# A change to a kernel

A Trainium2 kernel in raw Bass. Each change is traced through the code before it is run; then its result is given, and at the end why.

## The inputs

From the reference program:

~~~python
kernel_name = 'mk_xattn_ffn_d1_seqx_r4_17b2b6'
~~~

The reference program's inputs, by name, type and shape:

~~~text
x: float32 [1, 2048, 256]
ctx_1024: float32 [1, 1601, 256]
L0_xattn_w1: float32 [256, 1024]
L0_xattn_b1: float32 [1024]
L0_xattn_w2: float32 [1024, 256]
L0_xattn_b2: float32 [256]
L0_xattn_g1: float32 [256]
L0_xattn_beta1: float32 [256]
L0_xattn_g2: float32 [256]
L0_xattn_beta2: float32 [256]
L0_xattn_g3: float32 [256]
L0_xattn_beta3: float32 [256]
L0_ffn_wg: float32 [8, 256]
L0_ffn_w1: float32 [8, 512, 256]
L0_ffn_w3: float32 [8, 512, 256]
L0_ffn_w2: float32 [8, 256, 512]
~~~

## The kernel

This version passes the check below. Parts that the changes do not touch are left out, as marked.

~~~python
import numpy as np
import concourse.bass as bass
from concourse import mybir
from contextlib import ExitStack
F32, F16, U32, I32 = mybir.dt.float32, mybir.dt.float16, mybir.dt.uint32, mybir.dt.int32
ALU = mybir.AluOpType
ACT = mybir.ActivationFunctionType
X = mybir.AxisListType.X
P = 128
S, D = 2048, 256
L = 1601
DFF = 1024
NE, NI = 8, 512
TOP = 2
NT = S // P
KD = D // P
NZ = -(-L // P)
ZR = L - (NZ - 1) * P
KF = DFF // P
KI = NI // P
CH = 4 * P
TB = 4
NB = NT // TB
def full_tiles(blocks):
    return -(-(blocks * TB * TOP * P - NE * (P - 1)) // P)
PHASES = ((NB - 2, 0, full_tiles(NB - 2)),
          (NB - 1, full_tiles(NB - 2), full_tiles(NB - 1)),
          (NB, full_tiles(NB - 1), (TOP * S + NE * (P - 1)) // P))
EPS = 1e-5
WS = 64.0
SM = float(D) ** -0.5
MASKED = -60000.0
GS = 1024.0
SELF_SHIFT = -6.0
NP = KD * 2 + KI * D // CH
NJ = (TOP * S + NE * (P - 1)) // P
BL = NT
# ... lines 38 to 44 stand in the diff
def xattn_ffn_moe(nc, x, z, zT, w1, w2, wgT, we, b1, rows, out):
    with ExitStack() as ctx:
        def sb(name, shape, dt=F32):
            return ctx.enter_context(nc.sbuf_tensor(name, shape, dt))
        def sem(name):
            return ctx.enter_context(nc.semaphore(name))
        hrow = nc.dram_tensor("hrow", (S + SPARE * P, 2 * D), F16, kind="Internal").ap()
        ident = sb("ident", [P, P])
        ident16 = sb("ident16", [P, P], F16)
        mask = sb("mask", [P, P], F16)
        tri = sb("tri", [P, P], F16)
        ones = sb("ones", [P, P], F16)
        expo = sb("expo", [P, TB])
        bridge = sb("bridge", [P, 3])
        gap = sb("gap", [P, NJ])
        iota8 = sb("iota8", [P, NE])
        ebase = sb("ebase", [P, NE])
        cuts = sb("cuts", [P, NT])
        cutf = sb("cutf", [P, NT])
        tri8 = sb("tri8", [P, NE, NE])
        jot = sb("jot", [P, NJ])
# ... lines 66 to 72 left out
        arena = sb("arena", [P, NE * NP * 2 * CH], F16)
        ew = arena[:].rearrange("p (n a c) -> p n a c", a=2, c=CH)
        NA = NE * NP * 2 * CH
# ... lines 76 to 81 left out
        FREE0 = -(-NT * (DV + D) // (2 * CH))
        FREE1 = z0 // (2 * CH)
# ... lines 84 to 96 left out
        def row_cols(q, a, c):
            at, w = c * 2 * CH + a * (CH if c < 3 else P), CW[c]
            return prow[:, q, at:at + w]
        def prob_t(q, a, m, r):
            c, k = m // 4, m % 4
            at = q * 2 * NT * P + c * 2 * CH + a * (CH if c < 3 else P) + k * P
            return ph[:r, at:at + P]
        def ybT(u, a, k):
            if u == NB - 1 and a:
                return ph[:, 4096 + k * CH:4096 + (k + 1) * CH]
            return prow[:, k, ROW:ROW + CH] if a else ph[:, k * 2 * NT * P + ROW:k * 2 * NT * P + ROW + CH]
# ... lines 108 to 153 left out
        def q_row(t):
            return stage[:, t % 2, CH:PW].bitcast(F16)[:, :2 * D]
        def inside(buf, at, shape, dt=F32):
            n = int(np.prod(shape[1:]))
            v = buf[:].rearrange("p a b -> p (a b)")[:, at:at + n].bitcast(dt)
# ... lines 159 to 161 left out
        def route(j, at, shape, dt=F32):
            if j == 0:
                return inside(u, at, shape, dt)
            n = int(np.prod(shape[1:]))
            names = " ".join("abc"[:len(shape) - 1])
            return turned[:, at:at + n].bitcast(dt).rearrange(
# ... lines 168 to 178 left out
        def q_home(q, at, shape):
            v = stage[:, q, CH + at:CH + at + int(np.prod(shape[1:]))]
# ... lines 181 to 190 left out
        before = inside(qst, 7 * NJ, [P, NJ], U32)
# ... lines 192 to 206 left out
        def hot_rows(j):
            at = j * TB * TOP * P if j < NB - 1 else 5120
            return ph[:, at:at + TB * TOP * P].rearrange("p (k r) -> p k r", r=P)
# ... lines 210 to 218 left out
        ps = [ctx.enter_context(nc.psum_tensor(f"ps{n}", [P, CH], F32)) for n in range(8)]
        C_CH = -(-L // CH)
        CW = [CH] * (C_CH - 1) + [L - CH * (C_CH - 1)]
        psT = ps[4:6]
        psO = ps[6:8]
        psQ = ps[2:4]
        acc = ps[4:8]
        p16 = probT[:, 1].rearrange("p a t c -> p (a t c)").rearrange("p (s a c) -> p s a c", s=4, a=2)
        names = """vec_in b1_in x_pair x_in0 x_in1 x_in2 x_in3 consts fill_made z_in0 z_in1 z_in2 z_in3 stage_in0 stage_in1 st_hi st_lo
# ... lines 228 to 233 left out
            m_stat m_agg m_var m_rstd m_h m_hhi m_hlo h_t h_tr h_cp h_half r_logit r_lg r_rk r_used r_dl r_exp r_val r_cho r_rank r_run
            h_out x1_out fill_out r_count r_tab r_next r_made r_listed r_list chain links_p
            e_x0 e_x1 e_x2 e_x3 e_a0 e_a1 e_a2 e_a3 e_xtr e_xcp e_up e_sil e_act e_ahi e_alo e_down e_y
# ... lines 237 to 254 left out
        for k in range(KD):
            for a in range(0, DFF, CH):
                pieces.append((w1[k * P:(k + 1) * P, a:a + CH], wide(CH), w1s[:, 0, k, a:a + CH],
                               w1s[:, 1, k, a:a + CH], WS))
# ... lines 259 to 262 left out
        def expert_piece(n):
            return (we[n, :, :] if isinstance(n, int) else we[bass.ds(n, 1), :, :].rearrange("a p c -> p (a c)"),
                    wide(CH), ew[:, n, 0, :], ew[:, n, 1, :], WS)
# ... lines 266 to 273 left out
        def wait(eng, name, n):
            eng.wait_ge(sm[name], n)
# ... lines 276 to 299 left out
        def step_from(i):
            return sum(STEP_PIECES[:i]) + sum(len(CHUNK_PIECES[u]) for t, u in FIRST.items() if t < i)
# ... lines 302 to 306 left out
        def split_chunk(fn, eng, u, f):
            for n, at in enumerate(CHUNK_PIECES[u]):
                if at == f:
                    split_cross(fn, eng, chunk_from(u) + n)
        G_FF = N_SELF + len(cross)
        in_zT = -(-(z0 + 2 * NZ * D) // (2 * CH))
# ... lines 313 to 320 left out
        def rest_place(m):
            n = PLACE_OF[m % PLACES]
            if n < 4:
                return prob[:, 0, n * CH:(n + 1) * CH], f"z_in{n}", 16 * (N_SELF // SLOTS + m // PLACES + 1)
            if n < 6:
                q = (G_FF + n) % 2
                return stage[:, q, :CH], f"stage_in{q}", 16 * ((G_FF - N_SELF + 1 - q) // 2 + 1)
            return prob[:, 1, (n - 6) * CH:(n - 5) * CH], f"x_in{n - 6}", 32
# ... lines 329 to 366 left out
        NG = len(GROUPS)
        LAG = 2
        LAST_OF = [max(n for n, (j, _) in enumerate(GROUPS) if j == b) for b in range(NB)]
        def width_of(parts):
            return sum((TB - t0) * P for _, t0, _ in parts)
        L0_TRANS = {2: 1, 5: 2, 12: 3}
        L0_STATS = {2: 2, 9: 3}
        L0_NORM = {3: 2, 10: 3}
        L0_LOS = {2: 1, 5: 2, 12: 3}
        L0_VLO = {2: 1, 6: 2, 13: 3}
        S_ROWS = {LAST_OF[j] + LAG: j for j in range(NB - 1)}
        S_NORM = {LAST_OF[j] + LAG + 2: j for j in range(NB - 1)}
        FILL_AT = 8
        Q_AT = LAST_OF[2] + 3
        C_EARLY_AT = NG - 3
        SELF_PIECES = {7: 1}
        SELF_PIECES.update({s: 1 + s % 2 for s in range(14, 22)})
        SELF_PIECES.update({s: 2 - s % 2 for s in range(25, 33)})
        SELF_PIECES.update({s: 1 for s in range(33, NG)})
        assert sum(SELF_PIECES.values()) == N_SELF
# ... lines 387 to 394 stand in the diff
            return ps[2 - 2 * k] if u == NB - 1 else psT[k]
        def pv_sum(i):
            return ps[3][:, D:2 * D] if i == NT - 1 else psO[i % 2][:, :D]
        def q_cols(t):
# ... lines 399 to 420 stand in the diff
        def x_bank(n):
            if n < 2:
                return ps[2 - 2 * n][:, D:].bitcast(F16)
            return psT[n % 2][:, D:].bitcast(F16)
        block = ctx.enter_context(nc.Block())
        def store_x1(sp, j, tiles):
            wait(sp, "n_x1", j + 1)
            for n in tiles:
                sp.dma_start(out[n * P:(n + 1) * P, :], y[:, n, :]).then_inc(sm["x1_out"], 16)
        def h_turn(sp, j):
            wait(sp, "m_hlo", j + 1)
            for n in range(2):
                sp.dma_start_transpose(hT[:, 2 * n:2 * n + 2].rearrange("p m a k c -> p (m a k) c"),
                                       hs[:, 2 * n:2 * n + 2].rearrange("p m a d -> p (m a d)")
                                       ).then_inc(sm["h_t"], 16)
        def store_h(sp, j):
            wait(sp, "m_hlo", j + 1)
            sp.dma_start(hrow[j * TB * P:(j + 1) * TB * P, :].rearrange("(m p) c -> p m c", p=P),
                         hs.rearrange("p m a d -> p m (a d)")).then_inc(sm["h_out"], 16)
        @block.sync
        def _(sp):
# ... lines 442 to 486 left out
            for i in range(NT - 1):
# ... lines 488 to 508 left out
                for j, at in enumerate(FIRST_OUT):
                    if i in (at, at + 1):
                        store_x1(sp, j, range(j * TB + 2 * (i - at), j * TB + 2 * (i - at) + 2))
            def act_turn(n):
# ... lines 513 to 515 left out
                wait(sp, "e_alo", n + 1)
# ... lines 517 to 523 left out
            for n in range(NJ):
# ... lines 525 to 528 left out
                if n == H_AT:
# ... lines 530 to 533 left out
        def _(pool):
# ... lines 535 to 631 left out
            def rstd_of(pre, j):
                wait(pool, pre + "var", j + 1)
                g.tensor_tensor(rstd4[:], veps4[:], expo[:], ALU.pow).then_inc(sm[pre + "rstd"], 1)
            def out_scaled(j):
                rstd_of("n_", j)
# ... lines 637 to 671 left out
            def h_norm(j):
                rstd_of("m_", j)
# ... lines 674 to 706 left out
            rstd_of("n_", 2)
# ... lines 708 to 712 left out
            def gather(n):
# ... lines 714 to 718 left out
                wait(pool, "r_list", p + 1)
# ... lines 720 to 737 left out
                    pool.wait_ge(sm[f"e_add{(n - 1) % RING}"], done)
                    if n % RING != 1:
                        pool.wait_ge(sm[f"e_add{(n - 2) % RING}"], done)
                    g.tensor_tensor(gap[:, n:n + 1], expo[:, 0:1], expo[:, 0:1], ALU.mult)
                wait(pool, "e_y", n + 1)
                g.indirect_dma_start(out[:rows_of(p), :], bass.IndirectOffsetOnAxis(ridx[:, n:n + 1], 0),
                                     ys[:, n % RING, :], None, compute_op=ALU.add
                                     ).then_inc(sm[f"e_add{n % RING}"], 16)
            gather(0)
            gather(1)
            rstd_of("m_", 2)
            gather(2)
            gather(3)
            gather(4)
            rstd_of("n_", NB - 1)
            gather(5)
            gates(2)
            weigh(2)
            issued = 6
            for n in range(NJ):
                for _ in range(MOST):
# ... lines 759 to 768 stand in the diff
            add(NJ - 1)
        @block.scalar
        def _(act_):
            a = nc.scalar
            def copy(o, i):
                return a.activation(o, i, ACT.Copy)
            def l0_his(b):
                for k in range(KD):
                    wait(act_, "l0_tr", KD * b + k + 1)
                    copy(yT[:, 0, k, b * TB:(b + 1) * TB, :],
                         ps[2 + k][:].rearrange("p (m t) -> p m t", m=TB)).then_inc(sm["l0_hi"], 1)
                copy(yvh[:, b * TB:(b + 1) * TB, :D], y[:, b * TB:(b + 1) * TB, :]).then_inc(sm["l0_vhi"], 1)
            def c_exps(t, c):
                q, w = t % 2, CW[c]
                act_.wait_ge(sm["c_bias"], t + 1)
                a.activation(row_cols(q, 0, c), ps[c][:, :w], ACT.Exp, bias=nbias[:, q, :], scale=SM)
                a.activation(ps[c][:, :w], ps[c][:, :w], ACT.Exp, bias=nbias[:, q, :], scale=SM,
                             accum_out=esum[:, q, c:c + 1]).then_inc(sm["c_exp"], 1)
            def q_hi(t):
                if t > 2:
                    wait(act_, "s_y", t // TB + 1)
# ... lines 790 to 795 left out
            def s_exps(s):
                w = width_of(GROUPS[s][1])
                wait(act_, "s_scores", s + 1)
                a.activation(p16[:, s % 4, 0, :w], ps[s % 2][:, :w], ACT.Exp, bias=shift[:], scale=SM).then_inc(sm["s_exp"], 1)
                a.activation(ps[s % 2][:, :w], ps[s % 2][:, :w], ACT.Exp, bias=shift[:], scale=SM).then_inc(sm["s_exp"], 1)
# ... lines 801 to 842 left out
            def h_hi(j):
                wait(act_, "m_h", TB * (j + 1))
                if j:
                    wait(act_, "h_out", 16 * j)
                copy(hs[:, :, 0, :], h4).then_inc(sm["m_hhi"], 1)
            def h_copy(j, n):
                wait(act_, "h_tr", 2 * (j - 2) + n + 1)
                copy(hT[:, 2 * n:2 * n + 2].rearrange("p m a k c -> p (m a k c)"),
                     h_bank(j, n)[:].bitcast(F16)).then_inc(sm["h_cp"], 1)
# ... lines 852 to 857 left out
            def ffn(u):
                for f in range(KF):
# ... lines 860 to 864 left out
                    if u == 1 and f == 2:
                        h_hi(0)
                    if u == NB - 1 and f == 2:
                        out_scaled(2)
                    if u > 1:
                        for m in REST_AT[u].get(f, ()):
# ... lines 871 to 882 left out
            h_hi(1)
# ... lines 884 to 893 left out
            def silu(n, q):
                act_.wait_ge(sm["e_up"], n + 1)
                a.activation(sil[:, q, :], ps[2 * q][:], ACT.Silu, scale=1.0 / WS).then_inc(sm["e_sil"], 1)
            def act_hi(n, s):
# ... lines 898 to 900 left out
                copy(arow[:, s, 0, :], ps[2 * (s % 2) + 1][:]).then_inc(sm["e_ahi"], 1)
            def e_step(n, s, nxt=True):
                silu(n, s % 2)
                if nxt:
                    x_copy(n + 1, 1 - s % 2)
                act_hi(n, s)
            def weighted(n, s):
                act_.wait_ge(sm["e_down"], n + 1)
                wait(act_, "r_list", [p for p in range(3) if n >= PHASES[p][1]][-1] + 1)
                if n < RING:
                    wait(act_, "x1_out", 16 * TB * (NB - 2))
                else:
                    act_.wait_ge(sm[f"e_add{s}"], 4 * (n - s))
                a.activation(ys[:, s, :], psO[s % 2][:, :D], ACT.Copy, scale=rgate[:, n:n + 1]).then_inc(sm["e_y"], 1)
            x_copy(0, 0)
            x_copy(1, 1)
            h_hi(2)
            silu(0, 0)
            x_copy(2, 0)
            act_hi(0, 0)
            silu(1, 1)
            h_copy(2, 0)
            act_hi(1, 1)
            x_copy(3, 1)
            h_copy(2, 1)
            for n in range(2, E_LOOP):
# ... lines 927 to 939 stand in the diff
            copy(actT[:, (NJ - 1) % RING, 0].rearrange("p k c -> p (k c)"),
                 last_bank(0)).then_inc(sm["e_lcp"], 1)
        @block.tensor
        def _(pe):
            t = nc.tensor
            def mm3(o, lhs, rhs, first, last):
                for n, (a, b) in enumerate(PARTS):
                    r = t.matmul(o, lhs(a), rhs(b), start=first and n == 0, stop=last and n == 2)
                return r
            def l0_trans(b):
                if b:
                    wait(pe, "l0_lo", KD * b)
                for m in range(TB):
                    wait(pe, "l0_nrm", TB * b + m + 1)
                    for k in range(KD):
                        r = t.transpose(ps[2 + k][:, m * P:(m + 1) * P], y[:, b * TB + m, k * P:(k + 1) * P], ident[:])
                        if m == TB - 1:
                            r.then_inc(sm["l0_tr"], 1)
            def q_trans(t):
                wait(pe, "s_y", t // TB + 1)
# ... lines 960 to 966 left out
            def c_scores(t_, cs, first=False):
# ... lines 968 to 972 left out
                for c in cs:
# ... lines 974 to 986 left out
                    for k in range(KD):
                        r = mm3(ps[c][:, :w], lambda a: qT[:, q, a, k, :],
                                lambda b: zTs[:, b, k, c * CH:c * CH + w], k == 0, k == KD - 1)
# ... lines 990 to 993 left out
            def first_scores():
                for n, (k, a, b) in enumerate(((0, 0, 0), (1, 0, 0), (0, 0, 1), (0, 1, 0), (1, 0, 1), (1, 1, 0))):
# ... lines 996 to 999 left out
                    t.matmul(ps[0][:], yT[:, a, k, 0, :], yT[:, b, k, 0:TB, :], start=n == 0, stop=False)
                t.matmul(ps[0][:, :P], ident16[:], mask[:], start=False, stop=True).then_inc(sm["s_scores"], 1)
            def s_scores(s):
# ... lines 1003 to 1006 left out
                for n, (kt, t0, at) in enumerate(parts):
                    o = ps[s % 2][:, at:at + (TB - t0) * P]
# ... lines 1009 to 1012 left out
                    if diag:
                        r = t.matmul(ps[s % 2][:, at:at + P], ident16[:], mask[:], start=False, stop=True)
                r.then_inc(sm["s_scores"], 1)
            def s_pv(s):
                j, parts = GROUPS[s]
                wait(pe, "s_lo", s + 1)
                for kt, t0, at in parts:
                    wait(pe, "l0_vlo", kt // TB + 1)
                    for m in range(t0, TB):
# ... lines 1022 to 1025 left out
                        hi = p16[:, s % 4, 0, at + (m - t0) * P:at + (m - t0 + 1) * P]
                        lo = p16[:, s % 4, 1, at + (m - t0) * P:at + (m - t0 + 1) * P]
# ... lines 1028 to 1058 left out
            def c_pv(i):
# ... lines 1060 to 1064 left out
                else:
                    pe.wait_ge(sm["c_lo"], C_CH * NT)
                    wait(pe, "r_lg", 2)
# ... lines 1068 to 1107 left out
            def down(u, f):
# ... lines 1109 to 1116 left out
                for m in range(TB):
                    r = mm3(ps[4 + m][:, :D], lambda a: hidT[:, a, g % 4, m * P:(m + 1) * P],
# ... lines 1119 to 1123 left out
            def h_trans(j, half):
                wait(pe, "m_hlo", j + 1)
                if j < NB - 1:
                    pe.wait_ge(sm["c_lo"], C_CH * NT)
                for m in range(2):
                    for a in range(2):
                        for k in range(KD):
                            c = (m * 2 * KD + a * KD + k) * P
                            r = t.transpose(h_bank(j, half)[:].bitcast(F16)[:, c:c + P],
                                            hs[:, 2 * half + m, a, k * P:(k + 1) * P], ident16[:])
                r.then_inc(sm["h_tr"], 1)
            def logits(j):
                if j < 2:
                    wait(pe, "h_t", 32 * (j + 1))
                    pe.wait_ge(sm["c_lo"], C_CH * (AFTER_OF[j + 1] + 2))
                else:
                    wait(pe, "h_cp", min(2 * (j - 1), 3))
                if j == NB - 1:
                    wait(pe, "h_half", 1)
                for m in range(TB):
                    for k in range(KD):
                        r = mm3(lg_cols(j)[:, m * NE:(m + 1) * NE], lambda a: hT[:, m, a, k, :],
                                lambda b: wgs[:, b, k, :], k == 0, k == KD - 1)
                r.then_inc(sm["r_logit"], 1)
            def ranks(j):
                wait(pe, "consts", 25)
                wait(pe, "r_cho", j + 1)
                if j:
                    wait(pe, "r_run", j)
                for m in range(TB):
                    n = j * TB + m
                    o = rk_cols(j)[:, m * NE:(m + 1) * NE]
                    r = t.matmul(o, tri[:], cho[:, n, :], start=True, stop=n == 0)
                    for b in range(m):
                        r = t.matmul(o, ones[:], cho[:, j * TB + b, :], start=False, stop=j == 0 and b == m - 1)
                    if j:
                        r = t.matmul(o, ones[:], run[:, j - 1, :], start=False, stop=True)
                r.then_inc(sm["r_rank"], 1)
            def counts(p):
                wait(pe, "r_run", PHASES[p][0])
                t.matmul(count_cols(p), ones[:], run[:, PHASES[p][0] - 1, :], start=True,
                         stop=True).then_inc(sm["r_count"], 1)
            def make_lists(p):
                wait(pe, "r_made", p + 1)
                n = TB * TOP
                for k in range(pairs_of(p)):
                    r = t.matmul(list_cols(p), hot_rows(k // n)[:, k % n, :],
                                 spread(p)[:, k].rearrange("p a n -> p (a n)"),
                                 start=k == 0, stop=k == pairs_of(p) - 1)
                r.then_inc(sm["r_listed"], 1)
            for i in range(NT - 2):
# ... lines 1175 to 1192 left out
                if u:
                    logits(u - 1)
# ... lines 1195 to 1201 left out
                if u:
                    ranks(u - 1)
# ... lines 1204 to 1212 left out
            logits(1)
# ... lines 1214 to 1219 left out
            ranks(1)
            counts(0)
# ... lines 1222 to 1248 left out
            def e_ups(n, q):
                at = expert[n]
                pe.wait_ge(sm["e_xcp"], n + 1)
                if not (isinstance(n, int) and n < 2):
                    pe.wait_ge(sm["e_alo"], n - 1)
                for h in range(2):
                    for k in range(KD):
                        r = mm3(ps[2 * q + h][:], lambda a: xT[:, q, a * KD + k, :],
                                lambda b: ew[:, at + (k * 2 + h), b, :], k == 0, k == KD - 1)
# ... lines 1258 to 1260 left out
            def e_downs(n, s):
                q = s % 2
                at = expert.pop(n)
# ... lines 1264 to 1269 left out
                for k in range(KI):
                    r = mm3(psO[q][:, :D], lambda a: actT[:, s, a, k, :],
                            lambda b: ew[:, at + (2 * KD + k // 2), b, (k % 2) * D:(k % 2 + 1) * D],
# ... lines 1273 to 1277 left out
            up(3, 6)
            make_lists(0)
            down(3, 4)
            up(3, 7)
            down(3, 5)
            down(3, 6)
            wait(pe, "r_tab", 1)
            expert_of(0)
            down(3, 7)
            wait(pe, "f_lo", KF * NB - 2)
            x_trans(0, 0)
            wait(pe, "f_lo", KF * NB - 1)
            x_trans(1, 1)
            wait(pe, "f_lo", KF * NB)
            wait(pe, "st_lo", G_FF + len(rest))
            wait(pe, "e_xcp", 2)
            e_ups(0, 0)
            wait(pe, "n_u", NT)
            x_trans(2, 2)
            wait(pe, "r_list", 1)
            e_ups(1, 1)
# ... lines 1299 to 1318 stand in the diff
                    routing_read(2)
                if n == BEHIND:
                    wait(pe, "r_lg", NB - 1)
                if n >= BEHIND:
                    e_downs(n - BEHIND, (n - BEHIND) % RING)
# ... lines 1324 to 1345 stand in the diff
            e_downs(NJ - 3, (NJ - 3) % RING)
            def last_turn():
                for a, done in enumerate(("e_ahi", "e_alo")):
                    wait(pe, done, NJ)
                    for k in range(KI):
                        r = t.transpose(last_bank(a)[:, k * P:(k + 1) * P],
                                        arow[:, (NJ - 1) % RING, a, k * P:(k + 1) * P], ident16[:])
                    r.then_inc(sm["e_ltr"], 1)
            e_downs(NJ - 2, (NJ - 2) % RING)
            last_turn()
            e_downs(NJ - 1, (NJ - 1) % RING)
        @block.vector
        def _(dve):
            v = nc.vector
            links = [0]
            def link(ins):
                links[0] += 1
                ins.then_inc(sm["chain"], 1)
                dve.wait_ge(sm["chain"], links[0])
            def aggregate4(pre, b):
                for m in range(TB):
# ... lines 1367 to 1388 left out
            def l0_los(b):
                for k in range(KD):
                    wait(dve, "l0_hi", KD * b + k + 1)
                    v.tensor_tensor(yT[:, 1, k, b * TB:(b + 1) * TB, :],
                                    ps[2 + k][:].rearrange("p (m t) -> p m t", m=TB),
# ... lines 1394 to 1417 left out
            def maxes(pre, q, c, w, scores):
                dve.wait_ge(sm[pre + "scores"], scores)
                v.tensor_reduce(cmax[:, q, c:c + 1], ps[c][:, :w], X, ALU.max).then_inc(sm[pre + "cmax"], 1)
# ... lines 1421 to 1449 left out
            def between(ones_, others):
                for n in range(max(len(ones_), len(others))):
                    for part in (ones_, others):
                        if n < len(part):
                            part[n]()
# ... lines 1455 to 1466 left out
            def s_los(s):
                w = width_of(GROUPS[s][1])
                wait(dve, "s_exp", 2 * (s + 1))
                v.tensor_tensor(p16[:, s % 4, 1, :w], ps[s % 2][:, :w], p16[:, s % 4, 0, :w],
# ... lines 1471 to 1528 left out
            v.memset(prow[:, :, 2 * CH * 3:ROW].rearrange("p q (a c) -> p q a c", a=2)[:, :, :, ZR:], 0.0)
            def c_los(t, c):
                q, w = t % 2, CW[c]
                dve.wait_ge(sm["c_exp"], C_CH * t + c + 1)
                v.tensor_tensor(row_cols(q, 1, c), ps[c][:, :w], row_cols(q, 0, c),
# ... lines 1534 to 1557 left out
            def c_step(i):
# ... lines 1559 to 1569 left out
                between(early[1:], own)
# ... lines 1571 to 1598 left out
            def out_tile(j, m):
# ... lines 1600 to 1602 left out
                v.scalar_tensor_tensor(y[:, n, :], ps[4 + m][:, :D], 1.0 / WS, y[:, n, :],
# ... lines 1604 to 1619 left out
            def first_out(j):
                wait(dve, "n_rstd", j + 1)
                wait(dve, "n_cen", 2 * TB)
                wait(dve, "f_xb", j + 1)
                for m in range(TB):
                    r = v.scalar_tensor_tensor(blk(j, m), blk(j, m), rstd4[:, m:m + 1], xin[:, j % 2, m, :], ALU.mult,
                                               ALU.add)
                r.then_inc(sm["n_x1"], 1)
# ... lines 1628 to 1630 left out
            def x1_aggr(j):
                wait(dve, "m_stat", TB * (j + 1))
                aggregate4("m_", j)
            def h_norm(j):
                if j:
                    wait(dve, "r_logit", j)
                normalise4("m_", lambda m: y[:, j * TB + m, :], lambda m: h4[:, m, :], j, "m_h")
            def h_lo(j):
                wait(dve, "m_hhi", j + 1)
                v.tensor_tensor(hs[:, :, 1, :], h4, hs[:, :, 0, :], ALU.subtract).then_inc(sm["m_hlo"], 1)
            def choose_read(j):
                wait(dve, "r_logit", j + 1)
                if j:
                    dve.wait_ge(sm["c_scores"], C_CH * NT)
                else:
                    dve.wait_ge(sm["c_nrm"], AFTER_OF[1] + 1)
                v.tensor_scalar(logit(j).rearrange("p m e -> p (m e)"), lg_cols(j), 1.0 / WS, None,
                                ALU.mult).then_inc(sm["r_lg"], 1)
            def choose(j):
                wait(dve, "r_lg", j + 1)
                for m in range(TB):
                    r = v.max(top(j)[:, m, :], logit(j)[:, m, :])
                link(r)
                for m in range(TB):
                    r = v.max_index(topi(j)[:, m, :], top(j)[:, m, :], logit(j)[:, m, :])
                link(r)
                if j:
                    wait(dve, "r_exp", j)
                v.tensor_tensor(dl[:], top(j)[:, :, 1], top(j)[:, :, 0], ALU.subtract).then_inc(sm["r_dl"], 1)
                link(v.tensor_copy(topf[:], topi(j)[:, :, 0:TOP]))
                for c in range(TOP):
                    r = v.tensor_tensor(oh(j)[:, c], iota8[:].unsqueeze(1).broadcast_to([P, TB, NE]),
                                        topf[:, :, c].unsqueeze(2).broadcast_to([P, TB, NE]), ALU.is_equal)
                link(r)
                v.tensor_tensor(cho[:, j * TB:(j + 1) * TB, :], oh(j)[:, 0], oh(j)[:, 1], ALU.add).then_inc(sm["r_cho"], 1)
                wait(dve, "r_cho", j + 1)
                link(v.tensor_reduce(bsum, cho[:, j * TB:(j + 1) * TB, :].rearrange("p m e -> p e m"), X, ALU.add))
                if j:
                    v.tensor_tensor(run[:, j, :], run[:, j - 1, :], bsum, ALU.add).then_inc(sm["r_run"], 1)
                else:
                    v.tensor_copy(run[:, j, :], bsum).then_inc(sm["r_run"], 1)
            def place_read(j):
                wait(dve, "r_rank", j + 1)
                if 0 < j < NB - 1:
                    wait(dve, "r_count", j)
                v.tensor_tensor(slot(j), rk_cols(j).rearrange("p (m e) -> p m e", m=TB),
                                ebase[:].unsqueeze(1).broadcast_to([P, TB, NE]), ALU.add).then_inc(sm["r_rk"], 1)
            def place(j):
                wait(dve, "r_rk", j + 1)
                b = slice(j * TB, (j + 1) * TB)
                link(v.tensor_tensor(oh(j), oh(j), slot(j).unsqueeze(1).broadcast_to([P, TOP, TB, NE]), ALU.mult))
                link(v.tensor_reduce(slotf.rearrange("p m c -> p c m"), oh(j), X, ALU.add))
                link(v.tensor_copy(sloti, slotf))
                link(v.tensor_scalar(rowi, sloti, P - 1, None, ALU.bitwise_and))
                v.tensor_copy(places[:, b, :], rowi)
                link(v.tensor_tensor(keys[:, b, :], sloti, rowi, ALU.subtract))
            def rows_hot(j):
                b = slice(j * TB, (j + 1) * TB)
                k = TB * TOP
                dve.wait_ge(sm["c_pv"], NT - 1 if j < 2 else NT)
                link(v.tensor_tensor(hot_rows(j), iotaP[:].unsqueeze(1).broadcast_to([P, k, P]),
                                     places[:, b, :].rearrange("p t c -> p (t c)").unsqueeze(2).broadcast_to([P, k, P]),
                                     ALU.is_equal))
            def tiles_hot(p):
                _, n0, n1 = PHASES[p]
                k, n = pairs_of(p), n1 - n0
                dve.wait_ge(sm["c_pv"], NT)
                link(v.scalar_tensor_tensor(hot_tiles(p), tkey[:, n0:n1].unsqueeze(1).broadcast_to([P, k, n]), float(P),
                                            keys.rearrange("p t c -> p (t c)")[:, :k].unsqueeze(2).broadcast_to([P, k, n]),
                                            ALU.mult, ALU.is_equal))
            def spread_vals(p, which=range(3)):
                _, n0, n1 = PHASES[p]
                k, n = pairs_of(p), n1 - n0
                wait(dve, "r_val", PHASES[p][0])
                for a in which:
                    r = v.tensor_tensor(spread(p)[:, :, a, :], hot_tiles(p),
                                        vals[:, a].rearrange("p t c -> p (t c)")[:, :k].unsqueeze(2).broadcast_to([P, k, n]),
                                        ALU.mult)
                if which[-1] == 2:
                    r.then_inc(sm["r_made"], 1)
            def list_read(p):
                _, n0, n1 = PHASES[p]
                wait(dve, "r_listed", p + 1)
                o = list_cols(p).rearrange("p (a n) -> p a n", a=3)
                v.tensor_scalar(rgate[:, n0:n1], o[:, 1, :], 1.0 / (GS * WS), None, ALU.mult)
                if p < 2:
                    link(v.tensor_scalar(ridx[:, n0:n1], o[:, 0, :], -1.0, None, ALU.add))
                else:
                    link(v.scalar_tensor_tensor(padded, o[:, 0, :], 0.0, padi[:, :n1 - n0], ALU.is_equal, ALU.mult))
                    link(v.scalar_tensor_tensor(ridx[:, n0:n1], o[:, 0, :], -1.0, padded, ALU.add, ALU.add))
                v.scalar_tensor_tensor(rgate[:, n0:n1], o[:, 2, :], 1.0 / (GS * WS), rgate[:, n0:n1], ALU.mult,
                                       ALU.add).then_inc(sm["r_list"], 1)
            def table_counts(p):
                wait(dve, "r_count", p + 1)
                if p == 0:
                    for q in range(2):
                        dve.wait_ge(sm[f"c_q{q}"], 16 * ((NT - 5 + q) // 2 + 1))
                cut = cuts if p == 2 else cutf
                v.tensor_tensor(used, count_cols(p).unsqueeze(2).broadcast_to([P, NE, NT]),
                                cut[:].unsqueeze(1).broadcast_to([P, NE, NT]), ALU.is_gt).then_inc(sm["r_used"], 1)
# ... lines 1731 to 1744 left out
            def table_keys(p):
                _, n0, n1 = PHASES[p]
                nj, n = n1 - n0, NE - 1
                pa, ju, at = past[:, :nj, :], jump[:, :nj, :], slice(n0, n1)
                if p:
                    link(v.scalar_tensor_tensor(skip[:, :n], rem[:, :n], -1.0, more[:, :n], ALU.mult, ALU.add))
                else:
                    link(v.tensor_scalar(skip[:], rem[:], -1.0, float(BL), ALU.mult, ALU.add))
                link(v.tensor_tensor(ju, pa, skip[:, :n].unsqueeze(1).broadcast_to([P, nj, n]), ALU.mult))
                link(v.tensor_reduce(tabf[:, 1, at], ju, X, ALU.add))
                if p:
                    link(v.scalar_tensor_tensor(tkey[:, at], tabf[:, 1, at], taken[:, 0:1], jot[:, :nj], ALU.add, ALU.add))
                else:
                    link(v.tensor_tensor(tkey[:, at], tabf[:, 1, at], jot[:, :nj], ALU.add))
            def table_experts(p):
                _, n0, n1 = PHASES[p]
                at = slice(n0, n1)
                link(v.tensor_reduce(tabf[:, 0, at], past[:, :n1 - n0, :], X, ALU.add))
                v.tensor_scalar(tab[:, 0, at], tabf[:, 0, at], float(NP), None, ALU.mult).then_inc(sm["r_tab"], 1)
# ... lines 1764 to 1783 left out
            def rest_los(un, f):
                for m in REST_AT[un].get(f, ()):
                    rest_lo(dve, m)
            for i in range(NT - 2):
# ... lines 1788 to 1806 left out
                if un:
                    h_lo(un - 1)
                split_chunk(split_lo, dve, un, 2)
                for f in range(3, KF):
                    hid_lo(un, f)
                    split_chunk(split_lo, dve, un, f)
                    if un and f == 5:
                        choose_read(un - 1)
# ... lines 1815 to 1817 left out
                if un:
                    place_read(un - 1)
# ... lines 1820 to 1826 left out
            h_lo(1)
# ... lines 1828 to 1842 left out
            choose_read(1)
# ... lines 1844 to 1850 left out
            place_read(1)
            table_counts(0)
# ... lines 1853 to 1862 left out
            table_keys(0)
# ... lines 1864 to 1870 left out
            table_experts(0)
# ... lines 1872 to 1876 left out
            tiles_hot(0)
            spread_vals(0)
# ... lines 1879 to 1883 left out
            list_read(0)
# ... lines 1885 to 1897 left out
            h_lo(2)
            def gated(n, q):
                dve.wait_ge(sm["e_sil"], n + 1)
                v.scalar_tensor_tensor(ps[2 * q + 1][:], ps[2 * q + 1][:], 1.0 / WS, sil[:, q, :], ALU.mult,
                                       ALU.mult).then_inc(sm["e_act"], 1)
            def act_lo(n, s):
                dve.wait_ge(sm["e_ahi"], n + 1)
                v.tensor_tensor(arow[:, s, 1, :], ps[2 * (s % 2) + 1][:], arow[:, s, 0, :],
                                ALU.subtract).then_inc(sm["e_alo"], 1)
            def weighted(n, s):
# ... lines 1908 to 1911 left out
                v.tensor_scalar(ys[:, s, :], psO[s % 2][:, :D], rgate[:, n:n + 1], None,
                                ALU.mult).then_inc(sm["e_y"], 1)
            def e_step(n, s, out=None):
                o = n - BEHIND if out is None else out
                gated(n, s % 2)
                weighted(o, o % RING)
                act_lo(n, s)
            j = NB - 1
            gated(0, 0)
            act_lo(0, 0)
            gated(1, 1)
            for m in range(TB):
                out_stats(j, m)
            act_lo(1, 1)
            out_moments(j)
            for n in range(2, E_LOOP):
                gated(n, n % 2)
                if n == 2:
                    choose_read(2)
                    choose(2)
                if n == 3:
                    place_read(2)
                    table_counts(1)
                if n == 4:
                    table_starts(1)
                if n == 5:
# ... lines 1938 to 1958 stand in the diff
                if n == 3:
                    place(2)
                if n == 4:
                    table_keys(1)
                if n == 5:
# ... lines 1964 to 1991 stand in the diff
                e_step(n, n % RING)
            weighted(NJ - 4, (NJ - 4) % RING)
            e_step(NJ - 1, (NJ - 1) % RING, NJ - 3)
            wait(dve, "e_ltr", 2)
            v.tensor_copy(actT[:, (NJ - 1) % RING, 1].rearrange("p k c -> p (k c)"),
                          last_bank(1)).then_inc(sm["e_lcp"], 1)
            weighted(NJ - 2, (NJ - 2) % RING)
            weighted(NJ - 1, (NJ - 1) % RING)
def kernel(**inputs):
    import concourse.bacc as bacc
    from concourse.bass_utils import run_bass_kernel_spmd
    a = {k: np.asarray(v) for k, v in inputs.items()}
    f = "L0_xattn_"
    ctx_ = a["ctx_1024"][0]
    w13 = np.stack([a["L0_ffn_w1"].transpose(0, 2, 1), a["L0_ffn_w3"].transpose(0, 2, 1)], axis=1)
    w13 = w13.reshape(NE, 2, KD, P, NI).transpose(0, 2, 1, 3, 4).reshape(NE, 2 * KD, P, CH)
    w2t = a["L0_ffn_w2"].transpose(0, 2, 1).reshape(NE, KI // 2, 2, P, D).transpose(0, 1, 3, 2, 4)
    arrays = {
        "x_in": a["x"][0],
        "z_in": ctx_,
# ... lines 2012 to 2015 left out
        "we_in": np.concatenate([w13, w2t.reshape(NE, KI // 2, P, CH)], axis=1).reshape(NE * NP, P, CH),
# ... lines 2017 to 2019 left out
    arrays = {k: np.ascontiguousarray(v) for k, v in arrays.items()}
    nc = bacc.Bacc("TRN2", target_bir_lowering=False, num_devices=1)
    args = [nc.dram_tensor(k, v.shape, mybir.dt.from_np(v.dtype), kind="ExternalInput").ap()
            for k, v in arrays.items()]
# ... lines 2024 to 2027 left out
~~~

## The check

Each version is built for the chip and then run in the instruction-level simulator with its race detector on. The run must end, and the outputs must be finite and agree with the reference within bounds. A version can fail by a data race, a semaphore race, a deadlock, NaN or inf, wrong values, a read of memory that it has not written, or a refusal by the build. The simulator fills memory that was never written with NaN and refuses most reads of bytes that still belong to an earlier tile. The race detector takes semaphore waits and drains, with what follows from them, as order. Queue order serves between TensorE's matmuls and transposes, except in the row-tile case below; on another engine it does not order a compute instruction's write after an earlier compute instruction's read, whatever the distance. It also counts as data races, when nothing orders them, two engines on one PSUM bank and 32-partition quadrant, reads included; two matmuls from different row tiles of one tiling mode into one bank and quadrant; and two Pool instructions in which different Q7 cores both read or both write the same 16 partitions, the cores being counted from each operand's start partition. A wait on an engine's compute instruction covers its earlier compute instructions. Most reads of SBUF or PSUM bytes last written under another tensor's name are refused, padding included.

## Change 1, to the kernel above

~~~diff
--- before.py
+++ after.py
@@ -38,7 +38,7 @@
 PW = 832
 PARTS = ((0, 0), (0, 1), (1, 0))
 RING, AHEAD, BEHIND = 4, 8, 3
-GATHERS_FROM = {1: 4, 2: 11}
+GATHERS_FROM = {1: 4, 2: 10}
 MOST = 2
 SPARE = 4
 WARM, WARM_ON = 10, 3
@@ -387,8 +387,8 @@
         def pieces_at(s):
             n = sum(SELF_PIECES[b] for b in SELF_PIECES if b < s)
             return range(n, n + SELF_PIECES.get(s, 0))
-        H_AT, LOGITS_AT, RANKS_AT = 10, 11, 12
-        LISTS_AT = {7: 1, RANKS_AT + 3: 2}
+        H_AT, LOGITS_AT, RANKS_AT = 9, 10, 11
+        LISTS_AT = {6: 1, RANKS_AT + 3: 2}
         E_LOOP = 17
         ACT_END = 14
         def psY(u, k):
@@ -399,22 +399,26 @@
             return psQ[t][:, P:P + D] if t < 2 else psT[0][:, :D]
         def psU(f):
             return ps[f % 3]
-        def spare(n):
-            return 2 - 2 * (n % 2)
+        def behind(n):
+            return psT[n % 2]
         def h_bank(j, half):
-            return psO[half] if j == 2 else ps[spare(H_AT) + half]
+            if j == 2:
+                return psO[half]
+            return ps[3 - 2 * ((H_AT + 1) % 2)] if half else behind(H_AT)
         def lg_cols(j):
             if j < 2:
                 return ps[3][:, P:P + TB * NE]
-            return (psO[0] if j == 2 else ps[spare(LOGITS_AT)])[:, :TB * NE]
+            return (psO[0] if j == 2 else behind(LOGITS_AT))[:, :TB * NE]
         def rk_cols(j):
             if j < 2:
                 return ps[3][:, P + TB * NE:P + 2 * TB * NE]
-            return (psO[1] if j == 2 else ps[spare(RANKS_AT) + 1])[:, :TB * NE]
+            return (psO[1] if j == 2 else behind(RANKS_AT))[:, :TB * NE]
         def count_cols(p):
-            return (ps[3], psO[1], ps[spare(RANKS_AT)])[p][:, CH - NE:]
+            if p == 2:
+                return behind(RANKS_AT)[:, TB * NE:(TB + 1) * NE]
+            return (ps[3], psO[1])[p][:, CH - NE:]
         def list_cols(p):
-            bank = ps[3] if p == 0 else ps[spare([n for n in LISTS_AT if LISTS_AT[n] == p][0])]
+            bank = ps[3] if p == 0 else behind([n for n in LISTS_AT if LISTS_AT[n] == p][0])
             return bank[:, :3 * (PHASES[p][2] - PHASES[p][1])]
         def last_bank(a):
             return ps[2 - 2 * ((NJ - 1) % 2) + a][:].bitcast(F16)[:, :CH]
@@ -759,10 +763,10 @@
                     if n and issued < min(NJ, n + AHEAD) and n >= GATHERS_FROM.get(phase_of(issued), 0):
                         gather(issued)
                         issued += 1
+                if n == 4:
+                    rstd_of("m_", NB - 1)
                 if n:
                     add(n - 1)
-                if n == 4:
-                    rstd_of("m_", NB - 1)
                 if n == LOGITS_AT - 3:
                     gates(NB - 1)
                     weigh(NB - 1)
@@ -927,13 +931,13 @@
                 silu(n, n % 2)
                 if n > 2:
                     x_copy(n + 1, 1 - n % 2)
-                if n == H_AT:
-                    h_copy(NB - 1, 0)
-                if n == H_AT - 1:
-                    h_hi(NB - 1)
                 act_hi(n, n % RING)
                 if BEHIND <= n < ACT_END:
                     weighted(n - BEHIND, (n - BEHIND) % RING)
+                if n == H_AT - 1:
+                    h_hi(NB - 1)
+                if n == H_AT:
+                    h_copy(NB - 1, 0)
             for n in range(E_LOOP, NJ):
                 e_step(n, n % RING, n + 1 < NJ)
             wait(act_, "e_ltr", 1)
@@ -1299,20 +1303,27 @@
             h_trans(2, 0)
             h_trans(2, 1)
             x_trans(3, 3)
-            def halves_read():
-                wait(pe, "h_cp", 3)
-                wait(pe, "h_half", 1)
             def routing_read(j):
                 wait(pe, "r_rk", j + 1)
                 wait(pe, "r_used", j - (NB - 3) + 1)
-            def e_step(n, s, nxt=True, between=None, banks=None):
+            def e_step(n, s, nxt=True):
                 q = s % 2
-                if banks:
-                    banks()
+                if n == H_AT + 2:
+                    wait(pe, "h_half", 1)
                 e_ups(n, q)
-                if between:
+                if n == 2:
+                    wait(pe, "e_alo", 2)
+                    logits(2)
+                if n == H_AT + 1:
                     wait(pe, "e_alo", n)
-                    between()
+                    h_trans(NB - 1, 1)
+                    wait(pe, "h_cp", 3)
+                if n == LOGITS_AT + 1:
+                    wait(pe, "r_lg", NB)
+                if n == RANKS_AT + 1:
+                    routing_read(NB - 1)
+                if n - 1 in LISTS_AT:
+                    wait(pe, "r_list", LISTS_AT[n - 1] + 1)
                 if nxt:
                     x_trans(n + 1, (s + 1) % RING)
                 if n == BEHIND + 1:
@@ -1324,22 +1335,19 @@
                 if n == BEHIND:
                     ranks(2)
                     counts(1)
+                if n == H_AT:
+                    h_trans(NB - 1, 0)
+                if n == LOGITS_AT:
+                    logits(NB - 1)
+                if n == RANKS_AT:
+                    ranks(NB - 1)
+                    counts(2)
+                if n in LISTS_AT:
+                    make_lists(LISTS_AT[n])
                 if n == NJ - 2:
                     e_downs(NJ - 4, (NJ - 4) % RING)
-            def h_pair(j):
-                h_trans(j, 0)
-                h_trans(j, 1)
-            def routed(j):
-                ranks(j)
-                counts(j - (NB - 3))
-            work = {2: lambda: logits(2), H_AT: lambda: h_pair(NB - 1), LOGITS_AT: lambda: logits(NB - 1), RANKS_AT: lambda: routed(NB - 1)}
-            read = {H_AT: lambda: halves_read(), LOGITS_AT: lambda: wait(pe, "r_lg", NB),
-                    RANKS_AT: lambda: routing_read(NB - 1)}
-            for at, p in LISTS_AT.items():
-                work[at] = lambda p=p: make_lists(p)
-                read[at] = lambda p=p: wait(pe, "r_list", p + 1)
             for n in range(2, E_LOOP):
-                e_step(n, n % RING, n > 2, work.get(n), read.get(n - 1))
+                e_step(n, n % RING, n > 2)
             for n in range(E_LOOP, NJ - 1):
                 e_step(n, n % RING)
             e_ups(NJ - 1, (NJ - 1) % 2)
@@ -1938,21 +1946,16 @@
                     rows_hot(2)
                 if n == 6:
                     centre(j, (0, 1))
-                if LISTS_AT.get(n) == 1:
-                    list_read(1)
-                if n == H_AT - 1:
-                    h_lo(j)
-                if n == H_AT:
+                if n == 7:
+                    first_out(j)
+                if n == H_AT + 1:
                     wait(dve, "h_tr", 4)
                     v.tensor_copy(hT[:, 2:4].rearrange("p m a k c -> p (m a k c)"),
                                   h_bank(j, 1)[:].bitcast(F16)).then_inc(sm["h_half"], 1)
-                if n == LOGITS_AT:
-                    choose_read(j)
-                if n == RANKS_AT:
-                    place_read(j)
-                    table_counts(2)
-                if LISTS_AT.get(n) == 2:
-                    list_read(2)
+                if n == 12:
+                    table_keys(2)
+                if n == 13:
+                    spread_vals(2, (1,))
                 if n >= ACT_END:
                     weighted(n - BEHIND, (n - BEHIND) % RING)
                 act_lo(n, n % RING)
@@ -1964,28 +1967,33 @@
                     tiles_hot(1)
                     spread_vals(1)
                 if n == 6:
+                    list_read(1)
+                    table_experts(1)
                     centre(j, (2, 3))
-                    table_experts(1)
                 if n == 7:
-                    first_out(j)
                     for m in range(TB):
                         x1_stats(j, m)
                     x1_aggr(j)
                 if n == 8:
                     h_norm(j)
                     table_rest(1)
+                    h_lo(j)
                 if n == LOGITS_AT:
+                    choose_read(j)
                     choose(j)
                 if n == RANKS_AT:
+                    place_read(j)
+                    table_counts(2)
                     place(j)
                     table_starts(2)
-                if n == RANKS_AT + 1:
-                    table_keys(2)
+                if n == 12:
+                    tiles_hot(2)
+                    spread_vals(2, (0,))
+                if n == 13:
                     rows_hot(j)
-                if n == RANKS_AT + 2:
-                    tiles_hot(2)
-                    spread_vals(2)
-                if n == RANKS_AT + 3:
+                    spread_vals(2, (2,))
+                if n == 14:
+                    list_read(2)
                     table_experts(2)
                     table_rest(2)
             for n in range(E_LOOP, NJ - 1):
~~~

### Trace

1. The diff in order.
- GATHERS_FROM phase 2 starts at 10, not 11.
- H_AT, LOGITS_AT, RANKS_AT become 9, 10, 11, and LISTS_AT becomes {6: 1, 14: 2}.
- `spare` (banks 0 to 3) is replaced by `behind(n)` = psT[n % 2] (banks 4, 5). This covers h half 0, logits(3), ranks(3), counts(2) and both late lists. h half 1 goes to `ps[3 - 2 * ((H_AT + 1) % 2)]`.
- Pool: `rstd_of("m_", 3)` moves ahead of add(3).
- ScalarE: h_hi(3) and h_copy(3, 0) move behind `weighted`.
- TensorE: e_step is rewritten. Small work is issued after the downs, with its reader waits (h_cp, h_half, r_lg, r_rk, r_used, r_list) one step later, before x_trans.
- VectorE: first_out, the h half copy, choose_read, place_read, table_counts, list_read, table_keys, tiles_hot and spread_vals(2) move. spread_vals(2) is split in three.

2. Constants. full_tiles(2) = ceil(1032/128) = 9, full_tiles(3) = ceil(2056/128) = 17, NJ = 5112 // 128 = 39. Phases are tiles 0-8, 9-16, 17-38. E_LOOP is 17, so every named step lies in the first loop.

3. Pool order: can the moved rstd wait block itself? At n = 4 Pool issues gather(9) and gather(10), which need r_list 2 (VectorE step 6), then waits m_var 4 (x1_aggr(3), VectorE step 7), then add(3). The first user of add(3) on another engine is ScalarE `weighted(7)` at step 10, waiting e_add3 >= 16. VectorE step 7 needs only ScalarE up to act_hi(7), and weighted(4) to weighted(6) need add(0) to add(2), done by n = 3. At n = 7 `gates(3)` follows add(6) and depends on choose(3) of VectorE step 10. By then gathers up to 14 are issued. At n = 10 gather(17) waits r_list 3, from VectorE step 14. That step runs weighted(11), which needs add(7), already issued at n = 8. x_trans(15) in PE step 14 needs gather(15), issued at n = 8. No cycle appears in the printed lines. The slot waits inside `gather` are left out.

4. The h path. ScalarE step 8 ends with h_hi(3), waiting m_h 16 from VectorE h_norm(3) in step 8. act_hi(8) precedes it, so VectorE can pass act_lo(8), norm, and then wait m_hhi 4. This closes. PE step 9 issues h_trans(3, 0) into psT[1]. The x tile 9 there was copied, since e_ups(9) waited `e_xcp` 10. x_trans(10) of the same step uses psT[0]. In step 10 PE waits h_cp 3 (two copies for j = 2, then h_copy(3, 0) in ScalarE step 9) before x_trans(11) writes psT[1].

5. h half 1. H_AT + 1 = 10 is even, so the bank is ps[3]. Step 10 has q = 0, so e_ups(10) writes ps[0] and ps[1]. ps[3] belongs to tile 9, whose last reader is act_lo(9). `wait(pe, "e_alo", n)` with n = 10 covers it. VectorE copies after h_tr 4, and e_ups(11), which rewrites ps[3], follows `wait(pe, "h_half", 1)` at n = 11. The two copies into hT come after h_tr 3 and 4, which come behind logits(2) on TensorE. This closes.

6. logits(3), end of step 10, goes to psT[0][:, :32]. Its guards are h_cp 3 and h_half 1, and tile 10 was copied before e_ups(10). The reader is choose_read(3), after r_logit 4, incrementing r_lg to 4. PE waits r_lg 4 in step 11 before x_trans(12) goes to psT[0]. This closes.

7. ranks(3) and counts(2), end of step 11. `rk_cols(3)` is `behind(RANKS_AT)[:, :TB * NE]` = psT[1][:, 0:32]. `count_cols(2)` is `behind(RANKS_AT)[:, TB * NE:(TB + 1) * NE]` = psT[1][:, 32:40]. Both are bank 5 on all 128 partitions. Before the change they were ps[spare + 1] and ps[spare], two banks. Does the reader of the ranks wait for the counts matmul?

8. The PE stream is: last ranks matmul, `then_inc(sm["r_rank"], 1)` bringing it to 4; then counts(2), `wait(pe, "r_run", 4)`; then a matmul into psT[1][:, 32:40] with r_count to 3. r_run 4 comes from choose(3) in VectorE step 10, so it is soon met and does not order counts behind place_read(3).

9. The VectorE stream in step 11 is: gated(11), act_lo(11), `place_read(j)` with j = 3, `table_counts(2)`. place_read does `wait(dve, "r_rank", j + 1)`, then `if 0 < j < NB - 1: wait(dve, "r_count", j)`. NB is 4, so for j = 3 the condition is 0 < 3 < 3, false. The tensor_tensor then reads rk_cols(3) in bank 5 with only r_rank 4 met. The r_count 3 wait comes in table_counts(2), after this read was issued. For j = 2, where both lie in psO[1], the condition holds and the wait on r_count 2 closes it; for j = 3 nothing does.

10. Could another wait order them? Earlier VectorE waits in step 11 are e_sil 12 and e_ahi 12, coming through e_ups(11). That was issued before the ranks and says nothing of counts. No counts-side wait depends on r_rk 4; `routing_read(3)` stands in step 12, after counts. So a TensorE write and a VectorE read meet in one bank and quadrant with no order either way. Disjoint columns do not help: the Trainium skill's PSUM page says a different address in the same bank and quadrant still collides, and its rule is to guard by bank and quadrant.

11. Remaining places. make_lists(1) in step 6 uses psT[0], with r_list 2 awaited in step 7 before x_trans(8). make_lists(2) in step 14 uses psT[0], with r_list 3 awaited in step 15 before x_trans(16). spread_vals(2) in parts (0,), (1,), (2,) increments r_made once, on the last part, after rows_hot(3) and tiles_hot(2). table_keys(2) in step 12 follows table_starts(2) in step 11. These close on printed lines.

12. Weighing: the order of the moved waits gives no cycle. The unordered pair counts(2) against place_read(3) on bank 5 exists on every schedule, since no semaphore joins them. The forecast is a PSUM bank race reported in step 11.

Verdict before the run: it fails with a data race (chance of passing: 4 in 100).

### Result

The version failed with a data race.

~~~text
PsumBankConflict: PSUM bank conflict (core 0): DVE READ(ps5) and the earlier PE WRITE(ps5) both use PSUM bank 5, partitions 0-31, and nothing orders them: the earlier instruction is PE instruction #2858 and engine DVE is only synchronized with PE instructions through #2857.
Prior Instruction I-7444 :  PE Matmult wait:S[r_run]>=4 out=[dt.float32@ps5_set+32:[[512, 128], [1, 8]]] in=[dt.float16@qst_set+968:[[1024, 128], [1, 8]], dt.float16@ones_set:[[128, 128], [1, 128]]] start_tensor_calc=True stop_tensor_calc=True tile_size=(128, 128) tile_position=(0, 0)  update:S[r_count]++1
Current Instruction I-13289 : DVE TensorTensor wait:S[r_rank]>=4 out=[dt.float32@qT_set+160:[[512, 128], [1, 32]]] in=[dt.float32@ps5_set:[[512, 128], [1, 32]], dt.float32@ebase_set:[[8, 128], [0, 4], [1, 8]]] op=AluOpType.add  update:S[r_rk]++1
~~~

## Trying a fix

Step 9 found this fault: PE #2858 is the `counts(2)` matmul writing `ps5_set+32`, while the DVE read in `place_read(3)` is synchronized only through #2857, the last ranks matmul. The repair extends the `r_count` wait to j = 3, which now shares one bank.

~~~diff
--- before.py
+++ after.py
@@ -1680,5 +1680,5 @@
             def place_read(j):
                 wait(dve, "r_rank", j + 1)
-                if 0 < j < NB - 1:
+                if j:
                     wait(dve, "r_count", j)
                 v.tensor_tensor(slot(j), rk_cols(j).rearrange("p (m e) -> p m e", m=TB),
~~~

`place_read(3)` now waits `r_count` 3, which `counts(2)` raises, so its read follows the write in bank 5. That matmul needs only `r_run` 4 from `choose(3)` one step earlier, and `routing_read` comes after it on TensorE, so no cycle arises. Calls with j below 3 keep their waits. The remaining risk is a second fault in the moved work, over storage or slot waits in left-out lines; the printed waits close. Chance of passing: 82 in 100.

The patched version passed the check.

The run confirms, in the simulator, that `if j:` leaves neither a race nor a deadlock; the patched version was not run on a chip. The patch cures the fault, since the new wait is raised by the very matmul that was unordered. It gives up only the overlap of the ranks read with that matmul. `table_counts(2)` already waits for `r_count` 3, so the patch brings that wait ahead of the ranks read.

## Why change 1 failed

The deciding rule stands in the check and on the Trainium skill's PSUM page: two engines on one bank and quadrant need an order, disjoint columns included. Separate banks protected these lines before the change. That page reports PSUM_COLLISION and wrong read data when such accesses overlap, so a run on a chip could raise that error and read wrong ranks if the two meet in time (not run).

The trace in hindsight. The forecast was right. Steps 7 to 9 decided it. Recounted, step 3's gather count holds: with AHEAD 8, MOST 2 and issued = 6, the printed condition allows indices up to 14 at n = 7. Step 1 is too general in one sentence: `h_trans(NB - 1, 1)` and `logits(2)` are issued between the ups and the downs, and the wait for `h_half` stands before `e_ups`. Step 3 left the slot waits inside `gather` open, and steps 4 and 6 lean on `x_trans` and `x_copy`, whose bodies are left out. The patched version, changed only in `place_read`, settles for the simulator that the other moved waits neither deadlock nor race.

To carry over. When a change packs two TensorE outputs that used to have separate banks into one PSUM bank and quadrant, check that each read of the first output on another engine is ordered against the later matmul, either by waiting for it or by having it wait for the read, and re-evaluate any wait whose condition exempts that case.
